# A change to a kernel

A Trainium2 kernel in raw Bass. Each change is traced through the code before it is run; then its result is given, and at the end why.

## The inputs

The reference program's inputs, by name, type and shape:

~~~text
x: float32 [16, 512, 256]
adj: float32 [512, 512]
L0_gnn_Wq: float32 [256, 256]
L0_gnn_Wk: float32 [256, 256]
L0_gnn_Wv: float32 [256, 256]
L1_gnn_weight: float32 [256, 256]
L1_gnn_bias: float32 [256]
L2_gnn_w3_w: float32 [256, 512]
L2_gnn_w3_b: float32 [256]
L2_gnn_u3_w: float32 [256, 256]
L2_gnn_u3_b: float32 [256]
L2_gnn_w4_w: float32 [256, 512]
L2_gnn_w4_b: float32 [256]
L2_gnn_w5_w: float32 [256, 512]
L2_gnn_w5_b: float32 [256]
L2_gnn_u5_w: float32 [256, 256]
L2_gnn_u5_b: float32 [256]
L3_gnn_Wq: float32 [256, 256]
L3_gnn_bq: float32 [256]
L3_gnn_Wk: float32 [256, 256]
L3_gnn_bk: float32 [256]
L3_gnn_Wv: float32 [256, 256]
L3_gnn_bv: float32 [256]
L3_gnn_Wo: float32 [256, 256]
L3_gnn_bo: float32 [256]
~~~

## The kernel

This version passes the check below. Parts that the changes do not touch are left out, as marked.

~~~python
import numpy as np
from contextlib import ExitStack
import concourse.bass as bass
from concourse import mybir
F32 = mybir.dt.float32
F32R = mybir.dt.float32r
ALU = mybir.AluOpType
ACT = mybir.ActivationFunctionType
AX = mybir.AxisListType
P = 128
LANES = 2
STEPS = 3
HEADS = 8
EPS = 1e-5
NEG = 1.0e9
def gnn_stack(nc, x, adj, wq0, wk0, wv0, w1, b1, w3, bw3, u3, bu3, w4, bw4, w5, bw5, u5, bu5,
              wq, bq, wk, bk, wv, bv, wo, bo, out):
    B, N, D = x.shape
    NT = N // P
    DT = D // P
    ITERS = B // LANES
    HD = D // HEADS
    PAIRS = HEADS // 2
    HEADJOBS = LANES * HEADS
    QT = NT * HEADJOBS
    UNIT = 2 * DT * N
    LT = (NT - 1) * HEADJOBS
    RING = 3 * NT
    assert NT * D == DT * N and HD == 32 and N == 512 and D == 256
    xv = x.rearrange("(i l) (t p) d -> l i p t d", l=LANES, p=P)
    ov = out.rearrange("(i l) (t p) d -> l i p t d", l=LANES, p=P)
    with ExitStack() as ctx:
        def sb(name, shape, dt=F32):
            return ctx.enter_context(nc.sbuf_tensor(name, shape, dt))
        def sem(name):
            return ctx.enter_context(nc.semaphore(name))
        def sems(name, n=LANES):
            return [sem(f"{name}{k}") for k in range(n)]
# ... lines 39 to 42 left out
        W = {n: sb(f"W_{n}", [P, 2, DT, D], F32R) for n in wnames}
# ... lines 44 to 70 left out
        def fview(word, a, b):
            return fa[:, word:word + a * b].rearrange("p (a b) -> p a b", a=a)
        def rview(unit, a, b, units=1):
            return ra[:, unit * UNIT:(unit + units) * UNIT].rearrange("p (s a b) -> p s a b", a=a, b=b)
        def f32(v):
            return v.bitcast(F32)
        H, L = 0, 1
        XNS = [rview(0, NT, D), rview(1, NT, D)]
        HTS = [rview(2, DT, N), rview(3, DT, N)]
        AB = [rview(4, DT, N), rview(5, DT, N)]
        UB = [rview(8, DT, N), rview(9, DT, N)]
        RELH = [ra[:, (2 + l) * UNIT:(3 + l) * UNIT].rearrange("p (a b) -> p a b", a=NT) for l in range(2)]
        RELL = [ra[:, (4 + l) * UNIT:(5 + l) * UNIT].rearrange("p (a b) -> p a b", a=NT) for l in range(2)]
        STK = rview(0, 2, N, units=2)
        SRC = [rview(2, 4, N, units=2), rview(4, 4, N, units=2)]
        VP = ra[:, 6 * UNIT:8 * UNIT].rearrange("p (a e c) -> p a e c", e=2, c=P)
        X3T = rview(8, DT, N)
        PT = ra[:, 9 * UNIT:].rearrange("p (s b) -> p s b", b=N)
        REL = [fview(0, NT, N), fview(NT * N, NT, N)]
        XS = [fview(0, NT, D), fview(NT * N, NT, D)]
        hT = [fview(0, DT, N), fview(DT * N, DT, N)]
        tr, tz, thv = [fview((2 + k) * DT * N, DT, N) for k in range(3)]
        SC = fview(0, RING, N)
        XIN = [fview(2 * NT * N + l * NT * D, NT, D) for l in range(LANES)]
        assert (HEADJOBS - 2) % 3 == 2
        ps = ctx.enter_context(nc.psum_tensor("ps", [P, 8, N], F32))
        def pair(b):
            return ps[:, b:b + 2, :]
        Y = (6, 4)
        QK = ((2, 3, 4, 5), (4, 5, 6, 7))
        def natural(b):
            return ps[:, b:b + 2, :].rearrange("p b (t d) -> p (b t) d", d=D)
        adj_in = sem("adj_loaded"); w0_in = sem("layer_0_weights_loaded"); w2_in = sem("layer_2_weights_loaded")
        w3_in = sem("other_weights_loaded"); c_dve = sem("dve_chain")
        VIA_PSUM = ["g0", "wv0", "w4", "wd", "w5", "u3", "u5"]
        WT_BANK = [4, 5, 6, 7, 0, 1, 2]
        DIRECT = ["w1", "wk", "wv", "wo", "wq"]
        s_act = sem("setup_act"); s_dve = sem("setup_dve"); s_pe = sem("setup_pe"); s_pool = sem("setup_pool")
        NW, ND = len(VIA_PSUM), len(DIRECT)
        adjT_ps, wt_ps, flag_ps, crow_ps = 0, NT, NT + NW, NT + NW + 1
        adjT_h, wt_h, lo_sum, wd_h = 0, NT, NT + NW, NT + NW + 1
        deg, adjT_l, w2_sum, wt_l = 0, 1, 1 + NT, 1 + NT + 4
        lo_flag, flag, bv_r, biases = [wt_l + NW + k for k in range(4)]
        consts, deg_r, wq_s, wd_l, mask_r, vp_zero = 0, 5, 6, 7, 7 + ND, 8 + ND
        x_in = sems("x_loaded"); out_done = sems("out_stored")
        xT_ps = sems("xT_ps"); xT_h = sems("xT_h"); xT_l = sems("xT_l")
        xs_h = sems("x_split_h"); xs_l = sems("x_split")
        y_ps = sems("y_ps"); y_h = sems("y_h"); y_l = sems("y_l")
        s_ps = sems("gram_ps"); rel_f = sems("rel_masked"); rel_h = sems("rel_h"); rel_l = sems("rel_l")
# ... lines 120 to 125 left out
        x2_r = sems("x2_ready")
        hT_ps = sems("hT_ps"); hT_h = sems("hT_h")
        h_f = sems("h_ready"); hT_l = sems("hT_l")
        xn_h = sems("hn_h"); xn_l = sems("hn_l")
        tp_ps = sems("hn_ps")
        a_ps = sem("a_ps"); a_h = sem("a_h"); a_l = sem("a_l")
        r_ps = sem("r_ps"); r_t = sem("r_tanh"); z_ps = sem("z_ps"); z_t = sem("z_tanh")
        v_ps = sem("hv_ps"); v_t = sem("hv_tanh"); rh_l = sem("rh_l")
        x3_r = sems("x3_ready"); x3_ps = sems("x3T_ps"); x3_h = sems("x3T_h"); x3_l = sems("x3T_l")
        qk_ps = sems("qk_ps"); qk_h = sems("qk_h"); qk_l = sems("qk_l")
        vv_ps = sems("v_ps"); vv_h = sems("v_h"); vv_l = sems("v_l")
        stk = sems("stacked", 4)
        sc_ps = sem("score_ps"); ttr = sem("score_masked"); ex = sem("score_exp"); nrm = sem("prob_ready")
        rs_r = sem("row_sum_inverted")
        pt_ps = sem("probT_ps"); pt_h = sem("probT_h"); pt_l = sem("probT_l"); pv = sem("pv_done")
        ot_l = sem("ot_l")
        yo_ps = sems("attn_out_ps"); yo_r = sems("attn_out_read"); xc_r = sems("x3_plus_const")
        x4_r = sems("x4_ready")
        CHAIN = 48 + 8
        W3_LOADS = 4 + 8 + 7 + 2
        gates = {"dve": sem("dve_gate"), "pool": sem("pool_gate"), "sp": sem("sp_gate")}
        def settle(eng, who):
            eng.sem_inc(gates[who], 1)
# ... lines 149 to 157 left out
        def _(sp):
            def rows(ap):
                return ap.rearrange("(t p) d -> p t d", p=P)
# ... lines 161 to 181 left out
            with sp.Fori(0, ITERS) as it:
                for n in range(HEADJOBS):
                    l, h, slot = n // HEADS, n % HEADS, n % 4
                    if h % 4 == 0:
                        sp.wait_ge(qk_l[l], it * 4 + (h // 4 * 2 + 2))
                        settle(sp, "sp")
                    if n >= 4:
# ... lines 189 to 203 left out
        def _(gp):
# ... lines 205 to 213 left out
            def load_x(l, i, k):
                settle(gp, "pool")
                gp.dma_start(XIN[l], xv[l][i]).then_inc(x_in[l], 16)
            def split_x(l, k):
                gp.wait_ge(x_in[l], 16 * k + 16)
                settle(gp, "pool")
                nc.gpsimd.tensor_scalar(XNS[l][:, H], XIN[l], 1.0, 1.0, ALU.mult, ALU.mult).then_inc(xs_h[l], 1)
                gp.wait_ge(xs_h[l], k + 1)
                nc.gpsimd.tensor_tensor(XNS[l][:, L], XIN[l], f32(XNS[l][:, H]), ALU.subtract).then_inc(xs_l[l], 1)
# ... lines 223 to 229 left out
            for k, name in enumerate(DIRECT):
                gp.wait_ge(s_act, wd_h + k + 1)
                nc.gpsimd.tensor_tensor((Wo if name == "wo" else W[name])[:, L], direct[name],
                                        f32((Wo if name == "wo" else W[name])[:, H]), ALU.subtract).then_inc(s_pool, 1)
            gp.wait_ge(s_pool, wd_l + ND)
            gp.wait_ge(s_pe, crow_ps + 1)
# ... lines 236 to 238 left out
            with gp.Fori(0, ITERS) as it:
                def rstd_of(l, k):
                    gp.wait_ge(ln_v[l], it * 4 + (k + 1))
                    nc.gpsimd.tensor_tensor(rstd[:, l, :], veps[:, l, :], mhalf[:, 0:NT],
                                            ALU.pow).then_inc(ln_r[l], 1)
                def squares(l):
                    gp.wait_ge(sq_f[l], it + 1)
                    for t in range(1, NT):
                        nc.gpsimd.tensor_tensor(REL[l][:, 0], REL[l][:, 0], REL[l][:, t],
                                                ALU.add).then_inc(sq_s[l], 1)
                        if t < NT - 1:
                            gp.wait_ge(sq_s[l], it * (NT - 1) + t)
                def rnorm_of(l):
                    gp.wait_ge(ssq_c[l], it + 1)
                    nc.gpsimd.tensor_tensor(rnorm[:, l, :], ssq[:, l, :], mhalf[:, 0:NT],
                                            ALU.pow).then_inc(rn_r[l], 1)
                def add_row(l, row, signal):
                    for t in range(NT):
                        ins = nc.gpsimd.tensor_tensor(xn[:, l, t], xn[:, l, t], row[:, :], ALU.add)
                    ins.then_inc(signal[l], 1)
# ... lines 259 to 273 left out
                rstd_of(1, 2)
                for n in range(HEADJOBS):
                    for c in range(0, NT, 2):
                        gp.wait_ge(ex, it * QT + (n * NT + c + 2))
# ... lines 278 to 300 left out
        def _(act):
            def copy(dst, src):
                return nc.scalar.copy(dst, src)
            def xT_hi(l, k):
                act.wait_ge(xT_ps[l], k + 1)
                copy(HTS[l][:, H], pair(4 * l)).then_inc(xT_h[l], 1)
            def y_hi(l, k):
                act.wait_ge(y_ps[l], k + 1)
                copy(AB[l][:, H], pair(Y[l])).then_inc(y_h[l], 1)
            for t in range(NT):
                act.wait_ge(s_pe, adjT_ps + t + 1)
                copy(adjT[:, H, t], ps[:, t, :]).then_inc(s_act, 1)
            for k, name in enumerate(VIA_PSUM):
                act.wait_ge(s_pe, wt_ps + k + 1)
                copy(W[name][:, H], ps[:, WT_BANK[k], :].rearrange("p (a b) -> p a b", a=DT)).then_inc(s_act, 1)
            act.wait_ge(s_dve, adjT_l + NT)
            nc.scalar.activation(REL[0], f32(adjT[:, L]), ACT.Abs, accum_out=inexact[:, 0:1]).then_inc(s_act, 1)
            for l in range(LANES):
                xT_hi(l, 0)
            act.wait_ge(w3_in, 16 * W3_LOADS)
            for name in DIRECT:
                if name == "wq":
                    act.wait_ge(s_pool, wq_s + 1)
                copy((Wo if name == "wo" else W[name])[:, H], direct[name]).then_inc(s_act, 1)
            for l in range(LANES):
                y_hi(l, 0)
            act.wait_ge(s_dve, biases + 1)
            act.sem_inc(z_t, 1)
            act.sem_inc(v_t, 1)
            with act.Fori(0, ITERS) as it:
                v = it + 1
                def hi(dst, src, ready, signal, value=None):
                    act.wait_ge(ready, v if value is None else value)
                    copy(dst, src).then_inc(signal, 1)
                def hi_tiles(dst, b, ready, signal):
                    for o in range(DT):
                        hi(dst[:, H, o], ps[:, b + o], ready, signal, it * DT + (o + 1))
                def rel_hi(l):
                    for c in range(2):
                        t = slice(2 * c, 2 * c + 2)
                        hi(RELH[l][:, t], REL[l][:, t], rel_f[l], rel_h[l], it * 2 + (c + 1))
                def square(l):
                    act.wait_ge(rel_l[l], v)
                    nc.scalar.activation(REL[l][:, :, :], REL[l][:, :, :], ACT.Square).then_inc(sq_f[l], 1)
                rel_hi(0)
                square(0)
                rel_hi(1)
                hi_tiles(UB[0], 0, u_ps[0], u_h[0])
                square(1)
                hi_tiles(UB[1], 4, u_ps[1], u_h[1])
                hi(XNS[0][:, H], XS[0], x1s_f[0], x1s_h[0])
                hi_tiles(AB[0], 0, t_ps[0], t_h[0])
                hi(XNS[1][:, H], XS[1], x1s_f[1], x1s_h[1])
                hi_tiles(AB[1], 4, t_ps[1], t_h[1])
                hi(XNS[0][:, H], xn[:, 0], x2_r[0], xn_h[0])
                hi(HTS[0][:, H], pair(0), hT_ps[0], hT_h[0])
                for j in range(STEPS):
                    for l in range(LANES):
                        m = it * 6 + (j * 2 + l + 1)
                        o = 1 - l
                        hi(AB[0][:, H], pair(0), a_ps, a_h, m)
                        if j + l > 0 and not (l == 1 and j == STEPS - 1):
                            hi(HTS[o][:, H], hT[o], h_f[o], hT_h[o], it * 4 + (j + 1 + l))
                        if j + l > 0 and not (l == 1 and j == STEPS - 1):
                            hi(XNS[o][:, H], natural(6), tp_ps[o], xn_h[o], it * 3 + (j + l))
                        act.wait_ge(r_ps, m)
                        for d in range(DT):
                            ins = nc.scalar.activation(tr[:, d], ps[:, 2 + d], ACT.Tanh,
                                                       bias=cols[:, BR, d:d + 1], scale=0.5)
                        ins.then_inc(r_t, 1)
                        if l == 0 and j == 0:
                            hi(XNS[1][:, H], xn[:, 1], x2_r[1], xn_h[1])
                            hi(HTS[1][:, H], pair(6), hT_ps[1], hT_h[1])
                        act.wait_ge(z_ps, m)
                        for d in range(DT):
                            ins = nc.scalar.activation(tz[:, d], ps[:, 2 + d], ACT.Tanh,
                                                       bias=cols[:, BZ, d:d + 1], scale=0.5)
                        ins.then_inc(z_t, 1)
                        if l == 1 and j == STEPS - 1:
                            hi(X3T[:, H], pair(0), x3_ps[0], x3_h[0])
                        act.wait_ge(v_ps, m)
                        for d in range(DT):
                            ins = nc.scalar.activation(thv[:, d], ps[:, 4 + d], ACT.Tanh,
                                                       bias=cols[:, BH, d:d + 1])
                        ins.then_inc(v_t, 1)
                def qk_hi(l, i):
                    d, k = i // 2, i % 2
                    act.wait_ge(qk_ps[l], it * 4 + (i + 1))
                    nc.scalar.activation(SRC[l][:, d, 2 * k], ps[:, QK[l][i]], ACT.Identity,
                                         bias=cols[:, (BQ, BK)[k], d:d + 1]).then_inc(qk_h[l], 1)
                def v_hi(l, b):
                    act.wait_ge(s_pool, vp_zero + 1)
                    act.wait_ge(vv_ps[l], v)
                    src = natural(b).rearrange("p t (j e c) -> p (t j) e c", e=2, c=HD)
                    copy(VP[:, :, 0, 0:HD], src[:, :, 0])
                    copy(VP[:, :, 1, 2 * HD:3 * HD], src[:, :, 1]).then_inc(vv_h[l], 1)
                for i in range(4):
                    qk_hi(0, i)
                for n in range(-2, HEADJOBS + 1):
                    def prob_hi(q):
                        if 0 <= n < HEADJOBS:
                            if n > 0:
                                act.wait_ge(pv, it * QT + ((n - 1) * NT + q + 1))
                            hi(PT[:, 2 * q + H] if q < NT - 1 else pt_whole[:, :], ps[:, 4 + q], pt_ps, pt_h, it * QT + (n * NT + q + 1))
                    def exponentials(q):
                        if n + 2 < HEADJOBS:
                            g = ((n + 2) * NT + q) % RING
                            act.wait_ge(ttr, it * QT + ((n + 2) * NT + q + 1 + 2))
                            nc.scalar.activation(SC[:, g], SC[:, g], ACT.Exp, bias=nmax[:, g:g + 1], scale=-1.0,
                                                 accum_out=esum[:, g:g + 1]).then_inc(ex, 1)
                    prob_hi(0)
                    prob_hi(1)
                    exponentials(0)
                    prob_hi(2)
                    exponentials(1)
                    if n == -2:
                        v_hi(0, 2)
                    if n == -1:
                        hi(X3T[:, H], pair(6), x3_ps[1], x3_h[1])
                    prob_hi(3)
                    exponentials(2)
                    exponentials(3)
                    if n == -1:
                        for i in range(4):
                            qk_hi(1, i)
                    if n == HEADS:
                        v_hi(1, 0)
                for l in range(LANES):
                    xT_hi(l, it + 1)
                for l in range(LANES):
                    y_hi(l, it + 1)
        @block.vector
        def _(dve):
            TT, STT, TS = nc.vector.tensor_tensor, nc.vector.scalar_tensor_tensor, nc.vector.tensor_scalar
            steps = [0]
            def prep(ins):
                steps[0] += 1
                ins.then_inc(c_dve, 1)
            def settled():
                dve.wait_ge(c_dve, steps[0])
            def xT_lo(l, k):
                dve.wait_ge(xT_h[l], k + 1)
                TT(HTS[l][:, L], pair(4 * l), f32(HTS[l][:, H]), ALU.subtract).then_inc(xT_l[l], 1)
            def y_lo(l, k):
                dve.wait_ge(y_h[l], k + 1)
                TT(AB[l][:, L], pair(Y[l]), f32(AB[l][:, H]), ALU.subtract).then_inc(y_l[l], 1)
            dve.wait_ge(adj_in, 16)
            prep(nc.vector.reduce_sum(dtmp[:, 0, :], adj_n[:, :, :], AX.X))
            settled()
            TS(dtmp[:, 1, :], dtmp[:, 0, :], 1.2e-38, None, ALU.max).then_inc(s_dve, 1)
# ... lines 451 to 473 left out
            dve.wait_ge(s_pe, flag_ps + 1)
            nc.vector.tensor_copy(any_lo[:, :], ps[0:1, 2, 0:1]).then_inc(s_dve, 1)
            dve.wait_ge(w3_in, 16 * W3_LOADS)
            dve.wait_ge(s_pool, consts + 5)
# ... lines 478 to 494 left out
            with dve.Fori(0, ITERS) as it:
                v = it + 1
                done = [0]
                def link(ins):
                    done[0] += 1
                    ins.then_inc(c_dve, 1)
                    dve.wait_ge(c_dve, it * CHAIN + (steps[0] + done[0]))
                def lo(dst, src, hi, wait_sem, value, signal):
                    dve.wait_ge(wait_sem, value)
                    TT(dst, src, f32(hi), ALU.subtract).then_inc(signal, 1)
                def lo_tile(dst, b, o, ready, signal):
                    lo(dst[:, L, o], ps[:, b + o], dst[:, H, o], ready, it * DT + (o + 1), signal)
                def statistics(l):
                    for t in range(NT):
                        ins = nc.vector.bn_stats(stats[:, l, t, :], xn[:, l, t, :])
                    link(ins)
                    settle(dve, "dve")
                    for t in range(NT):
                        ins = nc.vector.bn_aggr(mv[:, l, t, :], stats[:, l, t, :])
                    link(ins)
                    TS(veps[:, l, :], mv[:, l, :, 1], EPS, None, ALU.add).then_inc(ln_v[l], 1)
                def normalize(l, k, signal):
                    dve.wait_ge(ln_r[l], it * 4 + (k + 1))
                    if k == 0:
                        link(TT(rsd[:, l, :], rstd[:, l, :], dinv[:, :], ALU.mult))
                        for t in range(NT):
                            ins = TS(XS[l][:, t], xn[:, l, t], mv[:, l, t, 0:1], rsd[:, l, t:t + 1],
                                     ALU.subtract, ALU.mult)
                        ins.then_inc(x1s_f[l], 1)
                    for t in range(NT):
                        ins = TS(xn[:, l, t], xn[:, l, t], mv[:, l, t, 0:1], rstd[:, l, t:t + 1],
                                 ALU.subtract, ALU.mult)
                    ins.then_inc(signal[l], 1)
                def residual(l, b, scale, x):
                    for t in range(NT):
                        ins = STT(xn[:, l, t], natural(b)[:, t], scale[:, t:t + 1], x[:, t],
                                  ALU.mult, ALU.add)
                    link(ins)
                def rel_of(l):
                    dve.wait_ge(s_ps[l], v)
                    for c in range(2):
                        t = slice(2 * c, 2 * c + 2)
                        TT(REL[l][:, t], pair(4 * l + 2 * c), adj_n[:, t], ALU.mult).then_inc(rel_f[l], 1)
                    for c in range(2):
                        t = slice(2 * c, 2 * c + 2)
                        dve.wait_ge(rel_h[l], it * 2 + (c + 1))
                        ins = TT(RELL[l][:, t], REL[l][:, t], f32(RELH[l][:, t]), ALU.subtract)
                    ins.then_inc(rel_l[l], 1)
                def norms(l):
                    dve.wait_ge(ssq_ps[l], v)
                    nc.vector.tensor_copy(ssq[:, l, :], ps[:, 4 * l, 0:NT]).then_inc(ssq_c[l], 1)
                def after_layer_0(l):
                    dve.wait_ge(rn_r[l], v)
                    dve.wait_ge(o_ps[l], v)
                    dve.wait_ge(out_done[l], it * 16 + 16)
                    dve.wait_ge(s_pool, wd_l + ND)
                    residual(l, 4 * l + 2, rnorm[:, l], XIN[l])
                    statistics(l)
                def after_layer_1(l):
                    dve.wait_ge(o1_ps[l], v)
                    dve.wait_ge(xb_r[l], v)
                    residual(l, 4 * l + 2, dinv, xn[:, l])
                    statistics(l)
                def enter_layer_2(l, b):
                    dve.wait_ge(hT_h[l], it * 3 + 1)
                    nc.vector.tensor_copy(hT[l], pair(b)).then_inc(h_f[l], 1)
                    TT(HTS[l][:, L], pair(b), f32(HTS[l][:, H]), ALU.subtract).then_inc(hT_l[l], 1)
                rel_of(0)
                rel_of(1)
                lo_tile(UB[0], 0, 0, u_h[0], u_l[0])
                lo_tile(UB[0], 0, 1, u_h[0], u_l[0])
                lo_tile(UB[1], 4, 0, u_h[1], u_l[1])
                norms(0)
                after_layer_0(0)
                lo_tile(UB[1], 4, 1, u_h[1], u_l[1])
                normalize(0, 0, x1_r)
                lo(XNS[0][:, L], XS[0], XNS[0][:, H], x1s_h[0], v, x1s_l[0])
                norms(1)
                after_layer_0(1)
                lo_tile(AB[0], 0, 0, t_h[0], t_l[0])
                lo_tile(AB[0], 0, 1, t_h[0], t_l[0])
                normalize(1, 0, x1_r)
                lo(XNS[1][:, L], XS[1], XNS[1][:, H], x1s_h[1], v, x1s_l[1])
                after_layer_1(0)
                lo_tile(AB[1], 4, 0, t_h[1], t_l[1])
                lo_tile(AB[1], 4, 1, t_h[1], t_l[1])
                normalize(0, 1, x2_r)
                lo(XNS[0][:, L], xn[:, 0], XNS[0][:, H], xn_h[0], it * 3 + 1, xn_l[0])
                enter_layer_2(0, 0)
                after_layer_1(1)
                def after_layer_2(l, count):
                    dve.wait_ge(tp_ps[l], count)
                    link(TT(xn[:, l], natural(6), xn[:, l], ALU.add))
                    statistics(l)
                def qk_lo(l, i):
                    d, k = i // 2, i % 2
                    dve.wait_ge(qk_h[l], it * 4 + (i + 1))
                    STT(SRC[l][:, d, 2 * k + L], ps[:, QK[l][i]], cols[:, (BQ, BK)[k], d:d + 1],
                        f32(SRC[l][:, d, 2 * k]), ALU.add, ALU.subtract).then_inc(qk_l[l], 1)
                for j in range(STEPS):
                    for l in range(LANES):
                        m = it * 6 + (j * 2 + l + 1)
                        o = 1 - l
                        last = l == 1 and j == STEPS - 1
                        lo(AB[0][:, L], pair(0), AB[0][:, H], a_h, m, a_l)
                        if j + l == 0:
                            normalize(1, 1, x2_r)
                        if j + l > 0 and not last:
                            lo(HTS[o][:, L], hT[o], HTS[o][:, H], hT_h[o], it * 3 + (j + 1 + l), hT_l[o])
                            lo(XNS[o][:, L], natural(6), XNS[o][:, H], xn_h[o], it * 3 + (j + 1 + l), xn_l[o])
                        if last:
                            after_layer_2(0, it * 3 + 3)
                        dve.wait_ge(r_t, m)
                        link(STT(tr, tr, 1.0, hT[l], ALU.add, ALU.mult))
                        link(nc.vector.tensor_copy(AB[1][:, H], tr))
                        TT(AB[1][:, L], tr, f32(AB[1][:, H]), ALU.subtract).then_inc(rh_l, 1)
                        if l == 0 and j == 0:
                            lo(XNS[1][:, L], xn[:, 1], XNS[1][:, H], xn_h[1], it * 3 + 1, xn_l[1])
                            enter_layer_2(1, 6)
                        if last:
                            normalize(0, 2, x3_r)
                            lo(X3T[:, L], pair(0), X3T[:, H], x3_h[0], v, x3_l[0])
                        dve.wait_ge(v_t, m + 1)
                        link(TT(thv, thv, hT[l], ALU.subtract))
                        dve.wait_ge(z_t, m + 1)
                        link(STT(tz, tz, 1.0, thv, ALU.add, ALU.mult))
                        if last:
                            qk_lo(0, 0)
                            qk_lo(0, 1)
                        STT(hT[l], tz, 0.5, hT[l], ALU.mult, ALU.add).then_inc(h_f[l], 1)
                def v_lo(l, b):
                    dve.wait_ge(vv_h[l], v)
                    src = natural(b).rearrange("p t (j e c) -> p (t j) e c", e=2, c=HD)
                    TT(VP[:, :, 0, HD:2 * HD], src[:, :, 0], f32(VP[:, :, 0, 0:HD]), ALU.subtract)
                    TT(VP[:, :, 1, 3 * HD:4 * HD], src[:, :, 1], f32(VP[:, :, 1, 2 * HD:3 * HD]),
                       ALU.subtract).then_inc(vv_l[l], 1)
                def after_layer_3(l):
                    dve.wait_ge(yo_ps[l], v)
                    dve.wait_ge(xc_r[l], v if l == 0 else it * NT + NT)
                    TT(xn[:, l], natural(2), xn[:, l], ALU.add).then_inc(yo_r[l], 1)
                qk_lo(0, 2)
                qk_lo(0, 3)
                dve.wait_ge(s_pool, mask_r + 1)
                for n in range(-2, HEADJOBS + 1):
                    def masked(q):
                        if n + 2 < HEADJOBS:
                            g = ((n + 2) * NT + q) % RING
                            dve.wait_ge(sc_ps, it * QT + ((n + 2) * NT + q + 1))
                            if n >= 1 and q == 0:
                                dve.wait_ge(pt_ps, it * QT + n * NT)
                            settle(dve, "dve")
                            nc.vector.tensor_tensor_reduce(
                                out=SC[:, g], in0=ps[:, ((n + 2) * NT + q) % 2], in1=mask[:, q], scale=-1.0,
                                scalar=3.0e38, op0=ALU.add, op1=ALU.min, accum_out=nmax[:, g:g + 1]
                            ).then_inc(ttr, 1)
                    def prob_lo(q):
                        if 0 <= n < HEADJOBS:
                            lo(PT[:, 2 * q + L], ps[:, 4 + q], PT[:, 2 * q + H], pt_h, it * QT + (n * NT + q + 1), pt_l)
                    masked(0)
                    masked(1)
                    if n == -2:
                        after_layer_2(1, it * 3 + 3)
                    if n == -1:
                        lo(X3T[:, L], pair(6), X3T[:, H], x3_h[1], v, x3_l[1])
                    prob_lo(0)
                    masked(2)
                    prob_lo(1)
                    masked(3)
                    prob_lo(2)
                    if n == -2:
                        v_lo(0, 2)
                        normalize(1, 2, x3_r)
                    if n == -1:
                        for i in range(4):
                            qk_lo(1, i)
                    if n >= 2 and n % 2 == 0:
                        pr = n // 2 - 1
                        tile, k = (pr % PAIRS) // 2, 2 * (pr % 2)
                        dst, src = SRC[pr // PAIRS], ps[:, 2 + pr % 2]
                        dve.wait_ge(pv, it * QT + n * NT)
                        link(nc.vector.tensor_copy(dst[:, tile, k + H], src))
                        TT(dst[:, tile, k + L], src, f32(dst[:, tile, k + H]), ALU.subtract).then_inc(ot_l, 1)
                    if n == HEADS:
                        v_lo(1, 0)
                        after_layer_3(0)
                        dve.wait_ge(yo_r[0], v)
                        statistics(0)
                    if n == HEADS + 1:
                        normalize(0, 3, x4_r)
                for l in range(LANES):
                    xT_lo(l, it + 1)
                after_layer_3(1)
                dve.wait_ge(yo_r[1], v)
                statistics(1)
                y_lo(0, it + 1)
                normalize(1, 3, x4_r)
                y_lo(1, it + 1)
                assert done[0] == CHAIN, done
        @block.tensor
        def _(pe):
            mm = nc.tensor.matmul
            def mm3(dst, w_h, w_l, m_h, m_l, first, last, again=False):
                mm(dst, w_h, m_h, start=first, stop=False, skip_group_check=again)
                mm(dst, w_l, m_h, start=False, stop=False, skip_group_check=again)
                return mm(dst, w_h, m_l, start=False, stop=last, skip_group_check=again)
            def through(b, w, src, first=True, last=True, again=False):
                for o in range(DT):
                    c = slice(o * P, (o + 1) * P)
                    for d in range(DT):
                        ins = mm3(ps[:, b + o, :], w[:, H, d, c], w[:, L, d, c], src[:, H, d], src[:, L, d],
                                  first and d == 0, last and d == DT - 1, again)
                return ins
            def gather(b, xs, mh, ml, o):
                c = slice(o * P, (o + 1) * P)
                for t in range(NT):
                    ins = mm3(ps[:, b + o, :], xs[:, H, t, c], xs[:, L, t, c], mh[:, t], ml[:, t],
                              t == 0, t == NT - 1)
                return ins
            def gather_adj(b, xs, tile_done=None):
                for o in range(DT):
                    mm(ps[:, b + o, :], xs[:, H, 0, o * P:(o + 1) * P], adjT[:, H, 0], start=True, stop=False)
                with pe.If(lo_words > 0):
                    for o in range(DT):
                        for t in range(NT):
                            mm(ps[:, b + o, :], xs[:, H, t, o * P:(o + 1) * P], adjT[:, L, t],
                               start=False, stop=False)
                for o in range(DT):
                    c = slice(o * P, (o + 1) * P)
                    for t in range(1, NT):
                        mm(ps[:, b + o, :], xs[:, H, t, c], adjT[:, H, t], start=False, stop=False)
                    for t in range(NT):
                        ins = mm(ps[:, b + o, :], xs[:, L, t, c], adjT[:, H, t], start=False, stop=t == NT - 1)
                    if tile_done:
                        ins.then_inc(tile_done, 1)
                return ins
            def to_natural(b, src, w):
                dst = natural(b)
                for t in range(NT):
                    c = slice(t * P, (t + 1) * P)
                    for d in range(DT):
                        ins = mm3(dst[:, t], src[:, H, d, c], src[:, L, d, c], w[:, H, d], w[:, L, d],
                                  d == 0, d == DT - 1)
                return ins
            def transpose_nodes(b, src):
                for d in range(DT):
                    for t in range(NT):
                        ins = nc.tensor.transpose(ps[:, b + d, t * P:(t + 1) * P], src[:, t, d * P:(d + 1) * P],
                                                  ident[:, :])
                return ins
            def transpose_features(b, src):
                dst = natural(b)
                for t in range(NT):
                    for d in range(DT):
                        ins = nc.tensor.transpose(dst[:, t, d * P:(d + 1) * P], src[:, d, t * P:(t + 1) * P],
                                                  ident[:, :])
                return ins
# ... lines 751 to 773 left out
            def x_transposed(l, k):
                pe.wait_ge(x_in[l], 16 * k + 16)
                transpose_nodes(4 * l, XIN[l]).then_inc(xT_ps[l], 1)
            def y_of(l, k):
                pe.wait_ge(xT_l[l], k + 1)
                through(Y[l], W["g0"], HTS[l]).then_inc(y_ps[l], 1)
            pe.wait_ge(s_dve, wt_l + NW)
            pe.wait_ge(s_dve, lo_flag + 1)
# ... lines 782 to 793 left out
            with pe.Fori(0, ITERS) as it:
                v = it + 1
                def gram(l):
                    pe.wait_ge(y_l[l], v)
                    for t in range(NT):
                        c = slice(t * P, (t + 1) * P)
                        for d in range(DT):
                            ins = mm3(ps[:, 4 * l + t, :], HTS[l][:, H, d, c], HTS[l][:, L, d, c],
                                      AB[l][:, H, d], AB[l][:, L, d], d == 0, d == DT - 1)
                    ins.then_inc(s_ps[l], 1)
                def u_of(l, o):
                    if o == 0:
                        pe.wait_ge(rel_l[l], v)
                        pe.wait_ge(xs_l[l], v)
                    gather(4 * l, XNS[l], RELH[l], RELL[l], o).then_inc(u_ps[l], 1)
                def out_0(l):
                    pe.wait_ge(u_l[l], it * DT + DT)
                    pe.wait_ge(sq_s[l], it * (NT - 1) + (NT - 1))
                    for t in range(NT):
                        ins = mm(ps[:, 4 * l, t:t + 1], REL[l][:, 0, t * P:(t + 1) * P], ones1[:, :],
                                 start=True, stop=True)
                    ins.then_inc(ssq_ps[l], 1)
                    to_natural(4 * l + 2, UB[l], W["wv0"]).then_inc(o_ps[l], 1)
                def t_of(l):
                    pe.wait_ge(x1s_l[l], v)
                    gather_adj(4 * l, XNS[l], t_ps[l])
                def out_1(l):
                    pe.wait_ge(s_pool, wd_l + ND)
                    pe.wait_ge(t_l[l], it * DT + DT)
                    to_natural(4 * l + 2, AB[l], W["w1"]).then_inc(o1_ps[l], 1)
                def h_transposed(l, b):
                    pe.wait_ge(x2_r[l], v)
                    transpose_nodes(b, xn[:, l]).then_inc(hT_ps[l], 1)
                gram(0)
                gram(1)
                u_of(0, 0)
                u_of(0, 1)
                u_of(1, 0)
                out_0(0)
                u_of(1, 1)
                out_0(1)
                t_of(0)
                out_1(0)
                t_of(1)
                out_1(1)
                h_transposed(0, 0)
                def x3_transposed(l, b):
                    pe.wait_ge(x3_r[l], v)
                    transpose_nodes(b, xn[:, l]).then_inc(x3_ps[l], 1)
                for j in range(STEPS):
                    for l in range(LANES):
                        m = it * 6 + (j * 2 + l + 1)
                        o = 1 - l
                        pe.wait_ge(xn_l[l], it * 3 + (j + 1))
                        if l == 0 and j == 0:
                            pe.wait_ge(hT_l[0], it * 3 + 1)
                        gather_adj(0, XNS[l]).then_inc(a_ps, 1)
                        pe.wait_ge(hT_l[l], it * 3 + (j + 1))
                        pe.wait_ge(z_t, m)
                        through(2, W["u3"], HTS[l], last=False)
                        if j + l > 0:
                            pe.wait_ge(h_f[o], it * 4 + (j + 1 + l))
                            transpose_features(6, hT[o]).then_inc(tp_ps[o], 1)
                        pe.wait_ge(a_l, m)
                        through(2, W["w4"], AB[0], first=False).then_inc(r_ps, 1)
                        pe.wait_ge(v_t, m)
                        through(4, W["w5"], AB[0], last=False)
                        if l == 0 and j == 0:
                            h_transposed(1, 6)
                        pe.wait_ge(r_t, m)
                        through(2, W["wd"], AB[0], first=False, again=True).then_inc(z_ps, 1)
                        if l == 1 and j == STEPS - 1:
                            x3_transposed(0, 0)
                        pe.wait_ge(rh_l, m)
                        through(4, W["u5"], AB[1], first=False).then_inc(v_ps, 1)
                def qk_of(l, i):
                    w = W[("wq", "wk")[i % 2]]
                    c = slice(i // 2 * P, (i // 2 + 1) * P)
                    for d in range(DT):
                        ins = mm3(ps[:, QK[l][i], :], w[:, H, d, c], w[:, L, d, c], X3T[:, H, d], X3T[:, L, d],
                                  d == 0, d == DT - 1)
                    ins.then_inc(qk_ps[l], 1)
                pe.wait_ge(x3_l[0], v)
                pe.wait_ge(z_t, it * 6 + 7)
                qk_of(0, 0)
                qk_of(0, 1)
                pe.wait_ge(v_t, it * 6 + 7)
                qk_of(0, 2)
                qk_of(0, 3)
                pe.wait_ge(qk_l[0], it * 4 + 2)
                to_natural(2, X3T, W["wv"]).then_inc(vv_ps[0], 1)
                pe.wait_ge(h_f[1], it * 4 + 4)
                transpose_features(6, hT[1]).then_inc(tp_ps[1], 1)
                for n in range(-2, HEADJOBS + 1):
                    if 0 <= n < HEADJOBS:
                        pe.wait_ge(nrm, it * QT + (n + 1) * NT)
                    s = n - 1
                    pr = s // 2
                    if n >= 1:
                        if n == 1:
                            pe.wait_ge(vv_l[0], v)
                        if s % 2 == 0 and pr % PAIRS >= 2:
                            pe.wait_ge(ot_l, it * (HEADJOBS // 2) + (pr - 1))
                        if s == HEADS:
                            pe.wait_ge(yo_r[0], v)
                            pe.wait_ge(vv_l[1], v)
                    if n == HEADS + 1:
                        pe.wait_ge(vv_l[1], v)
                    for k in range(NT):
                        if n >= 1 and k < NT - 1:
                            pe.wait_ge(pt_l, it * LT + (s * (NT - 1) + k + 1))
                        elif n >= 1:
                            pe.wait_ge(pt_h, it * QT + (s + 1) * NT)
                        if n == 0:
                            pe.wait_ge(qk_l[1], it * 4 + (k + 1))
                        if 0 <= n < HEADJOBS:
                            for q in range(NT):
                                ins = nc.tensor.transpose(ps[:, 4 + k, q * P:(q + 1) * P],
                                                          SC[:, (n * NT + q) % RING, k * P:(k + 1) * P],
                                                          ident[:, :])
                            ins.then_inc(pt_ps, 1)
                        if n >= 1:
                            w = VP[:, k * PAIRS + pr % PAIRS, s % 2, :]
                            dst = ps[:, 2 + pr % 2, :]
                            if k < NT - 1:
                                mm(dst, w, PT[:, 2 * k + H], start=s % 2 == 0 and k == 0, stop=False)
                                mm(dst, w, PT[:, 2 * k + L], start=False, stop=False).then_inc(pv, 1)
                            else:
                                mm(dst, f32(w), pt_whole[:, :], start=False, stop=s % 2 == 1).then_inc(pv, 1)
                        if n == -1 and k == 2:
                            x3_transposed(1, 6)
                        if n + 2 < HEADJOBS:
                            g = (n + 2) * NT + k
                            if k == 0:
                                slot = (n + 2) % 4
                                pe.wait_ge(stk[slot], it * (64 * HEADJOBS // 4) + 64 * ((n + 2) // 4 + 1))
                            pe.wait_ge(ttr, it * QT + (g + 1))
                            mm(ps[:, g % 2, :], STK[:, slot, 0, k * P:(k + 1) * P], STK[:, slot, 1, :],
                               start=True, stop=True).then_inc(sc_ps, 1)
                    if n == -1:
                        pe.wait_ge(x3_l[1], v)
                        for i in range(4):
                            qk_of(1, i)
                    if n == HEADS:
                        pe.wait_ge(ttr, it * QT + ((n + 3) * NT + 2))
                        to_natural(0, X3T, W["wv"]).then_inc(vv_ps[1], 1)
                    if n == HEADJOBS:
                        pe.wait_ge(ttr, it * QT + (QT + 2))
                        for l in range(LANES):
                            x_transposed(l, it + 1)
                    if n == HEADS or n == HEADJOBS:
                        l = n // HEADS - 1
                        pe.wait_ge(ot_l, it * (HEADJOBS // 2) + n // 2)
                        dst = natural(2)
                        for t in range(NT):
                            c = slice(t * P, (t + 1) * P)
                            for pr in range(PAIRS):
                                k = 2 * (pr % 2)
                                ins = mm3(dst[:, t], SRC[l][:, pr // 2, k + H, c], SRC[l][:, pr // 2, k + L, c],
                                          Wo[:, H, pr], Wo[:, L, pr], pr == 0, pr == PAIRS - 1)
                        ins.then_inc(yo_ps[l], 1)
                for l in range(LANES):
                    y_of(l, it + 1)
_INS = ["x", "adj", "L0_gnn_Wq", "L0_gnn_Wk", "L0_gnn_Wv", "L1_gnn_weight", "L1_gnn_bias",
# ... lines 958 to 960 left out
def kernel(**inputs):
# ... lines 962 to 965 left out
    for name in _INS:
        a = np.ascontiguousarray(inputs[name])
        arrays[f"in_{name}"] = a
        args.append(nc.dram_tensor(f"in_{name}", a.shape, mybir.dt.from_np(a.dtype), kind="ExternalInput").ap())
    shape = tuple(inputs["x"].shape)
    args.append(nc.dram_tensor("out_0", shape, F32, kind="ExternalOutput").ap())
# ... lines 972 to 975 left out
~~~

## The check

Each version is built for the chip and then run in the instruction-level simulator with its race detector on. The run must end, and the outputs must be finite and agree with the reference within bounds. A version can fail by a data race, a semaphore race, a deadlock, NaN or inf, wrong values, a read of memory that it has not written, or a refusal by the build. The simulator fills memory that was never written with NaN and refuses most reads of bytes that still belong to an earlier tile.

## Change 1, to the kernel above

~~~diff
--- before.py
+++ after.py
@@ -97,7 +97,8 @@
         def pair(b):
             return ps[:, b:b + 2, :]
         Y = (6, 4)
-        QK = ((2, 3, 4, 5), (4, 5, 6, 7))
+        QK = ((2, 3, 4, 5), (3, 3, 2, 3))
+        QK_AFTER = {0: 0, 1: 1, 3: 2, 5: 3}
         def natural(b):
             return ps[:, b:b + 2, :].rearrange("p b (t d) -> p (b t) d", d=D)
         adj_in = sem("adj_loaded"); w0_in = sem("layer_0_weights_loaded"); w2_in = sem("layer_2_weights_loaded")
@@ -335,6 +336,9 @@
                 def hi_tiles(dst, b, ready, signal):
                     for o in range(DT):
                         hi(dst[:, H, o], ps[:, b + o], ready, signal, it * DT + (o + 1))
+                def enter(l, b):
+                    hi(HTS[l][:, H], pair(b), hT_ps[l], hT_h[l])
+                    copy(hT[l], pair(b)).then_inc(h_f[l], 1)
                 def rel_hi(l):
                     for c in range(2):
                         t = slice(2 * c, 2 * c + 2)
@@ -353,7 +357,7 @@
                 hi(XNS[1][:, H], XS[1], x1s_f[1], x1s_h[1])
                 hi_tiles(AB[1], 4, t_ps[1], t_h[1])
                 hi(XNS[0][:, H], xn[:, 0], x2_r[0], xn_h[0])
-                hi(HTS[0][:, H], pair(0), hT_ps[0], hT_h[0])
+                enter(0, 2)
                 for j in range(STEPS):
                     for l in range(LANES):
                         m = it * 6 + (j * 2 + l + 1)
@@ -370,7 +374,7 @@
                         ins.then_inc(r_t, 1)
                         if l == 0 and j == 0:
                             hi(XNS[1][:, H], xn[:, 1], x2_r[1], xn_h[1])
-                            hi(HTS[1][:, H], pair(6), hT_ps[1], hT_h[1])
+                            enter(1, 6)
                         act.wait_ge(z_ps, m)
                         for d in range(DT):
                             ins = nc.scalar.activation(tz[:, d], ps[:, 2 + d], ACT.Tanh,
@@ -411,6 +415,8 @@
                     prob_hi(0)
                     prob_hi(1)
                     exponentials(0)
+                    if n - 1 in QK_AFTER:
+                        qk_hi(1, QK_AFTER[n - 1])
                     prob_hi(2)
                     exponentials(1)
                     if n == -2:
@@ -420,9 +426,6 @@
                     prob_hi(3)
                     exponentials(2)
                     exponentials(3)
-                    if n == -1:
-                        for i in range(4):
-                            qk_hi(1, i)
                     if n == HEADS:
                         v_hi(1, 0)
                 for l in range(LANES):
@@ -554,10 +557,11 @@
                     dve.wait_ge(o1_ps[l], v)
                     dve.wait_ge(xb_r[l], v)
                     residual(l, 4 * l + 2, dinv, xn[:, l])
+                    if l == 1:
+                        enter_layer_2(0, 2)
                     statistics(l)
                 def enter_layer_2(l, b):
                     dve.wait_ge(hT_h[l], it * 3 + 1)
-                    nc.vector.tensor_copy(hT[l], pair(b)).then_inc(h_f[l], 1)
                     TT(HTS[l][:, L], pair(b), f32(HTS[l][:, H]), ALU.subtract).then_inc(hT_l[l], 1)
                 rel_of(0)
                 rel_of(1)
@@ -580,7 +584,6 @@
                 lo_tile(AB[1], 4, 1, t_h[1], t_l[1])
                 normalize(0, 1, x2_r)
                 lo(XNS[0][:, L], xn[:, 0], XNS[0][:, H], xn_h[0], it * 3 + 1, xn_l[0])
-                enter_layer_2(0, 0)
                 after_layer_1(1)
                 def after_layer_2(l, count):
                     dve.wait_ge(tp_ps[l], count)
@@ -605,6 +608,8 @@
                         if last:
                             after_layer_2(0, it * 3 + 3)
                         dve.wait_ge(r_t, m)
+                        if j == 0:
+                            dve.wait_ge(h_f[l], it * 4 + 1)
                         link(STT(tr, tr, 1.0, hT[l], ALU.add, ALU.mult))
                         link(nc.vector.tensor_copy(AB[1][:, H], tr))
                         TT(AB[1][:, L], tr, f32(AB[1][:, H]), ALU.subtract).then_inc(rh_l, 1)
@@ -652,21 +657,19 @@
                             lo(PT[:, 2 * q + L], ps[:, 4 + q], PT[:, 2 * q + H], pt_h, it * QT + (n * NT + q + 1), pt_l)
                     masked(0)
                     masked(1)
-                    if n == -2:
-                        after_layer_2(1, it * 3 + 3)
                     if n == -1:
+                        normalize(1, 2, x3_r)
+                        v_lo(0, 2)
                         lo(X3T[:, L], pair(6), X3T[:, H], x3_h[1], v, x3_l[1])
                     prob_lo(0)
+                    if n - 1 in QK_AFTER:
+                        qk_lo(1, QK_AFTER[n - 1])
                     masked(2)
                     prob_lo(1)
                     masked(3)
                     prob_lo(2)
                     if n == -2:
-                        v_lo(0, 2)
-                        normalize(1, 2, x3_r)
-                    if n == -1:
-                        for i in range(4):
-                            qk_lo(1, i)
+                        after_layer_2(1, it * 3 + 3)
                     if n >= 2 and n % 2 == 0:
                         pr = n // 2 - 1
                         tile, k = (pr % PAIRS) // 2, 2 * (pr % 2)
@@ -836,7 +839,7 @@
                 out_1(0)
                 t_of(1)
                 out_1(1)
-                h_transposed(0, 0)
+                h_transposed(0, 2)
                 def x3_transposed(l, b):
                     pe.wait_ge(x3_r[l], v)
                     transpose_nodes(b, xn[:, l]).then_inc(x3_ps[l], 1)
@@ -845,10 +848,10 @@
                         m = it * 6 + (j * 2 + l + 1)
                         o = 1 - l
                         pe.wait_ge(xn_l[l], it * 3 + (j + 1))
-                        if l == 0 and j == 0:
-                            pe.wait_ge(hT_l[0], it * 3 + 1)
                         gather_adj(0, XNS[l]).then_inc(a_ps, 1)
                         pe.wait_ge(hT_l[l], it * 3 + (j + 1))
+                        if j == 0:
+                            pe.wait_ge(h_f[l], it * 4 + 1)
                         pe.wait_ge(z_t, m)
                         through(2, W["u3"], HTS[l], last=False)
                         if j + l > 0:
@@ -892,6 +895,8 @@
                     if n >= 1:
                         if n == 1:
                             pe.wait_ge(vv_l[0], v)
+                        if s in (2, 4, 6):
+                            pe.wait_ge(qk_l[1], it * 4 + (s // 2 + 1))
                         if s % 2 == 0 and pr % PAIRS >= 2:
                             pe.wait_ge(ot_l, it * (HEADJOBS // 2) + (pr - 1))
                         if s == HEADS:
@@ -904,8 +909,10 @@
                             pe.wait_ge(pt_l, it * LT + (s * (NT - 1) + k + 1))
                         elif n >= 1:
                             pe.wait_ge(pt_h, it * QT + (s + 1) * NT)
-                        if n == 0:
-                            pe.wait_ge(qk_l[1], it * 4 + (k + 1))
+                        if n == 0 and k == 0:
+                            pe.wait_ge(qk_l[0], it * 4 + 4)
+                        if n == 0 and k == 2:
+                            pe.wait_ge(x3_l[1], v)
                         if 0 <= n < HEADJOBS:
                             for q in range(NT):
                                 ins = nc.tensor.transpose(ps[:, 4 + k, q * P:(q + 1) * P],
@@ -930,10 +937,16 @@
                             pe.wait_ge(ttr, it * QT + (g + 1))
                             mm(ps[:, g % 2, :], STK[:, slot, 0, k * P:(k + 1) * P], STK[:, slot, 1, :],
                                start=True, stop=True).then_inc(sc_ps, 1)
-                    if n == -1:
-                        pe.wait_ge(x3_l[1], v)
-                        for i in range(4):
-                            qk_of(1, i)
+                    if n in QK_AFTER:
+                        i = QK_AFTER[n]
+                        if i == 0:
+                            pe.wait_ge(x3_l[1], v)
+                            pe.wait_ge(vv_l[0], v)
+                        elif i == 1:
+                            pe.wait_ge(qk_l[1], it * 4 + 1)
+                        else:
+                            pe.wait_ge(ot_l, it * (HEADJOBS // 2) + (i - 1))
+                        qk_of(1, i)
                     if n == HEADS:
                         pe.wait_ge(ttr, it * QT + ((n + 3) * NT + 2))
                         to_natural(0, X3T, W["wv"]).then_inc(vv_ps[1], 1)
~~~

### Trace

1. Hunks in order.
- `QK[1]` becomes banks (3, 3, 2, 3); `QK_AFTER = {0: 0, 1: 1, 3: 2, 5: 3}` is new.
- Scalar engine: new `enter(l, b)`, which is the old hi copy plus `copy(hT[l], pair(b)).then_inc(h_f[l], 1)`. It is called with (0, 2) and (1, 6), so lane 0 moves from banks 0-1 to 2-3.
- Scalar engine: `qk_hi(1, ·)` moves from n = -1 to n = 1, 2, 4, 6.
- Vector engine: `enter_layer_2` loses its hT copy; lane 0's call moves inside `after_layer_1(1)`. The step loop gains a wait on `h_f[l]` at j = 0.
- Vector engine: `after_layer_2(1)` moves to the end of n = -2. `normalize(1, 2)` and `v_lo(0, 2)` move to n = -1, and `qk_lo(1, ·)` to n = 1, 2, 4, 6.
- Tensor engine: `h_transposed(0, 2)`; the hT_l wait before `gather_adj(0)` is dropped; an h_f wait is added.
- Tensor engine: new waits at s = 2, 4, 6 on `qk_l[1]`; n = 0 waits on `qk_l[0]` and `x3_l[1]`; `qk_of(1, i)` is spread over n = 0, 1, 3, 5.

2. Are banks 2-3 free for `h_transposed(0, 2)`? Their last content is `out_1(0)`, read by `residual(0, 2, ...)`, which ends in `link`. `x2_r[0]` comes later on that engine, and the transpose waits for it. Free.

3. Does `gather_adj(0, XNS[0])` lose an ordering without the hT_l wait? Banks 0-1 last held `t_of(0)`, read by the scalar hi and vector lo. `out_1(0)` waited `t_l[0] >= it*2+2` earlier on the same queue. XNS is covered by `xn_l`. The hT_l wait still stands before `through(2, u3)`, now the writer of banks 2-3, with `h_f >= it*4+1` beside it for the scalar copy. Both readers are covered.

4. Does the scalar engine write hT over live data? hT[0] is words 0..1023, also XS[0]; hT[1] is 1024..2047, inside REL[0]. XS[0]'s vector reader signals `x1s_l[0]`, which `t_of(0)` awaits before `hT_ps[0]` can rise. REL[0]'s pool sums reach the tensor engine through `sq_s` in `out_0(0)`, and its matmul reads precede on that queue, where matmuls complete in program order. The chain reaches `hT_ps`.

5. Who reads hT before it is written? The vector engine's first read is `STT(tr, tr, 1.0, hT[l], ...)`, behind the new `h_f[l] >= it*4+1`. The transposes and scalar hi copies wait for 2 or more. Increments per trip are one scalar and three vector, four as before. The vector increments come only after the wait on the scalar one. The next trip's scalar increment follows `hT_ps`, hence `x2_r`, hence the last vector one. No wait can be met by the wrong increment.

6. Lane 1, banks 6-7: the next writer is `transpose_features(6, hT[0])` at j = 0, l = 1. It sits after `hT_l[1] >= it*3+1` and `h_f[1] >= it*4+1`, so both readers have finished.

7. In `enter`, hT_h rises after the first copy, and the second copy reads the same two banks while the vector TT, released by hT_h, reads them too. Does anything separate them? Lane 1: the vector engine waits hT_h[1] and issues the TT at once; nothing orders it against the copy. Both are reads, so no value depends on the order. The Trainium skill (PSUM page) says that ScalarE and VectorE reads of one bank and quadrant at once collide on the chip. That is a real hardware hazard. As a memory race it lacks a write, and whether the check reports read against read is not shown. It remains open as a risk.

8. Does entering lane 0 inside `after_layer_1(1)` hang? The vector engine waits `o1_ps[1]`, then `hT_h[0]`. The tensor engine goes from `out_1(1)` to `h_transposed(0, 2)`, which needs `x2_r[0]`, signalled earlier. The scalar engine reaches `enter(0, 2)` after XNS[0]. No cycle. The Python closures are all defined before the calls.

9. `after_layer_2(1)` used to wait `tp_ps[1]` before masked(2), which writes SC words 1024 on, that is hT[1]. Is that order lost? `transpose_features(6, hT[1])` precedes the first score matmul on the tensor queue. masked(q) waits `sc_ps`, raised by a later matmul; completion is in program order. The order survives. Link counts are unchanged, so CHAIN stays 56.

10. n = -1: does the moved normalize hang? masked(0), masked(1) need scores 4 and 5, issued at k = 0, 1. `ttr >= 5` and 6 for these are met, the printed scalar waits treating ttr as two ahead. Then normalize needs the pool's `rstd_of(1, 2)`, fed by statistics at the end of n = -2. The pool reaches it before its `ex` loop. `x3_transposed(1, 6)` at k = 2 precedes score 6. The scalar copy of X3T follows exponentials(1), then the vector lo, then masked(2). `v_lo(0, 2)` needs `vv_h[0]` from scalar n = -2. It proceeds. Lines 259 to 273 and 278 to 300 of the pool are left out.

11. n = 0 transposes fill banks 4-7. Banks 4 and 5 held `QK[0][2:]`, closed by `qk_l[0] >= it*4+4`; banks 6 and 7 held lane 1's x3 transpose, closed by `x3_l[1] >= v` before k = 2.

12. Banks 2 and 3 in the head loop. pv uses bank 2 at n = 1, 2 (pr 0), bank 3 at n = 3, 4, bank 2 at 5, 6, bank 3 at 7, 8.
- After n = 0, i = 0 in bank 3: `vv_l[0]` covers the old v read.
- After n = 1, i = 1 in bank 3: `qk_l[1] >= 1`. s = 2 waits for 2 before pv enters bank 3.
- After n = 3, i = 2 in bank 2: `ot_l >= 1`, pr 0 read. s = 4 waits for 3.
- After n = 5, i = 3 in bank 3: `ot_l >= 2`, pr 1 read. s = 6 waits for 4.
An open pv group is always in the other bank, so no start flag clears its bits.

13. Deadlock among these waits? After n = 1 the tensor engine needs the vector `qk_lo(1, 0)` at n = 1, behind prob_lo(0) (`pt_h` 5, transposes of k = 0) and the scalar `qk_hi`, behind exponentials(0) (`ttr` 15, masked(0), score 12 at k = 0). All were issued in the tensor body before the wait. `ot_l >= 1` comes from vector n = 2, whose pv 8 ends in tensor n = 2; `ot_l >= 2` likewise from n = 4. Each i is produced one trip before its hi and lo, and the s waits come after.

14. The sync queue waits `qk_l[1]` 2 at head 8 and 4 at head 12. The tensor engine needs stacked head 8 at n = 6 and head 12 at n = 10; qk_l reaches 2 at vector n = 2 and 4 at n = 6. X3T keeps lane 1 until `to_natural(0, X3T, ...)` at n = 8. SRC[1] (units 4-5) is overwritten by outputs only from n = 10. The slot waits in lines 189 to 203 are left out.

15. Weighing: every write against read found has a semaphore, and no cycle appears. The riskiest new write is `copy(hT[l], pair(b))`, closed by the `h_f[l]` waits at j = 0. The one open point is step 7's unordered pair of reads in one bank, a possible PSUM conflict but harmless to values. The forecast is a pass, with a race as the alternative.

Verdict before the run: it passes the check (chance of passing: 66 in 100).

### Result

The version failed with a data race.

~~~text
PsumBankConflict: PSUM bank conflict (core 0): DVE READ(ps) and the earlier Activation READ(ps) both use PSUM bank 2, partitions 0-31, and nothing orders them: the earlier instruction is Activation instruction #40 and engine DVE is only synchronized with Activation instructions through #39.
Prior Instruction I-795 : ACT TensorCopy out=[dt.float32@fa_set:[[6144, 128], [1, 1024]]] in=[dt.float32@ps_set+1024:[[4096, 128], [1, 1024]]]  update:S[h_ready0]++1
Current Instruction I-1663 : DVE TensorTensor wait:S[hT_h0]>=R[DVE_tmp_1649] out=[dt.float32r@ra_set+5120:[[22016, 128], [1, 1024]]] in=[dt.float32@ps_set+1024:[[4096, 128], [1, 1024]], dt.float32@ra_set+4096:[[22016, 128], [1, 1024]]] op=AluOpType.subtract  update:S[hT_l0]++1
~~~

## Trying a fix

Step 7 found this: I-795, Activation #40, is the copy signalling `h_ready0`, and I-1663 is the vector subtract, synchronized only through #39 by `hT_h0`. Both read bank 2. The subtract must wait for `h_f[l]`; placing that in `enter_layer_2` cures lane 1's banks 6-7 too.

~~~diff
--- before.py
+++ after.py
@@ -563,4 +563,5 @@
                 def enter_layer_2(l, b):
                     dve.wait_ge(hT_h[l], it * 3 + 1)
+                    dve.wait_ge(h_f[l], it * 4 + 1)
                     TT(HTS[l][:, L], pair(b), f32(HTS[l][:, H]), ALU.subtract).then_inc(hT_l[l], 1)
                 rel_of(0)
~~~

The scalar copy's increment makes `h_f[l]` reach `it*4+1`, so the subtract starts after both scalar reads in either lane. That copy needs only `hT_ps`, so no cycle appears, and the three vector increments per trip come later. `link` counts are unchanged. The main risk is a second fault hidden in the rearranged head loop, whose pool and sync parts are partly left out; the traced bank orders make a pass more likely. Chance of passing: 80 in 100.

The patched version passed the check.

The run confirms that waiting for `h_f[l]` closes the reported pair; lane 1 gets the same wait by the shared function, and the patched version was not run on a chip. This cures the fault with real order. The change's later vector wait `if j == 0: dve.wait_ge(h_f[l], it * 4 + 1)` is now redundant, since each lane's `enter_layer_2` comes before it.

## Why change 1 failed

The deciding rule is in the message and on the Trainium skill's PSUM page: a ScalarE read and a VectorE read of one bank and quadrant at once collide, with an error and mostly wrong data. Before the change the vector engine did both later reads itself, so no second engine read the bank after `hT_h`. On a chip the run would be harmed whenever the reads overlap (not run).

The trace in hindsight. Step 7 found the pair and its missing order, then left it as a risk because "whether the check reports read against read is not shown". The check as printed indeed does not say whether a bank conflict counts; the result shows that it counts as a data race. But the PSUM page, which the step itself cites, includes reads against reads. That rule and the single wait `dve.wait_ge(hT_h[l], it * 3 + 1)` were enough to show that the kernel is not correct on the chip, which is a strong reason to forecast a failure.

The step's "no value depends on the order" is false by the same page. Step 15 repeats the mistake with "harmless to values", and its "every write against read found has a semaphore" tests the wrong class of pair.

Step 7 argued only lane 1, while lane 0 has the same shape and is the one reported. Steps 3 and 6 are sound about later writers of the banks, but they do not order the two readers against each other. The recounts in steps 5, 12 and 13 hold, and in the patched version the check found no second fault behind this one.

To carry over. When a PSUM read moves from VectorE to ScalarE or back, pair it with every access of that bank and quadrant on another engine, reads included, and require an order by semaphore in which one starts after the other has completed, since two reads collide as a read and a write do.
